# A change to a kernel

A Trainium2 kernel in raw Bass. Each change is traced through the code before it is run; then its result is given, and at the end why.

## The inputs

From the reference program:

~~~python
kernel_name = 'mk_flamingo_gated_d4_seqx_r4_7c7bfb'
~~~

The reference program's inputs, by name, type and shape:

~~~text
x: float32 [4, 512, 256]
ctx_1024: float32 [4, 1024, 256]
mask_BxSxS2_bf1: bool [4, 512, 1024]
g_xattn: float32 [4]
g_ffn: float32 [4]
L0_xattn_wq: float32 [256, 256]
L0_xattn_bq: float32 [256]
L0_xattn_wk: float32 [256, 256]
L0_xattn_bk: float32 [256]
L0_xattn_wv: float32 [256, 256]
L0_xattn_bv: float32 [256]
L0_xattn_wo: float32 [256, 256]
L0_xattn_bo: float32 [256]
L0_ffn_w1: float32 [1024, 256]
L0_ffn_b1: float32 [1024]
L0_ffn_w2: float32 [256, 1024]
L0_ffn_b2: float32 [256]
L1_xattn_Wq: float32 [16, 256, 16]
L1_xattn_bq: float32 [16, 16]
L1_xattn_Wk: float32 [16, 256, 16]
L1_xattn_bk: float32 [16, 16]
L1_xattn_Wv: float32 [16, 256, 16]
L1_xattn_bv: float32 [16, 16]
L1_xattn_Wo: float32 [256, 256]
L1_xattn_bo: float32 [256]
L1_ffn_kernel: bfloat16 [256, 256]
L1_ffn_input_scale: float32 [1]
L1_ffn_kernel_scale: float32 [1]
L1_ffn_bias: bfloat16 [256]
L2_xattn_W: float32 [256, 256]
L2_xattn_b: float32 [256]
L2_ffn_W_r: float32 [256, 256]
L2_ffn_W_k: float32 [256, 256]
L2_ffn_W_v: float32 [256, 256]
L2_ffn_mu_r: float32 [256]
L2_ffn_mu_k: float32 [256]
L3_xattn_Wq: float32 [256, 256]
L3_xattn_bq: float32 [256]
L3_xattn_Wk: float32 [256, 256]
L3_xattn_bk: float32 [256]
L3_xattn_Wv: float32 [256, 256]
L3_xattn_bv: float32 [256]
L3_xattn_Wo: float32 [256, 256]
L3_xattn_bo: float32 [256]
L3_ffn_Wqkv: float32 [6, 256, 3072]
L3_ffn_q_scale: float32 [6, 64]
L3_ffn_k_scale: float32 [6, 64]
L3_ffn_Wo: float32 [6, 1024, 256]
L3_ffn_ln_g: float32 [6, 256]
L3_ffn_ln_b: float32 [6, 256]
L3_ffn_W1: float32 [6, 256, 1364]
L3_ffn_b1: float32 [6, 1364]
L3_ffn_W2: float32 [6, 682, 256]
L3_ffn_b2: float32 [6, 256]
~~~

## The kernel

This version passes the check below. Parts that the changes do not touch are left out, as marked.

~~~python
from contextlib import ExitStack
import numpy as np
import concourse.bass as bass
from concourse import mybir
ALU = mybir.AluOpType
ACT = mybir.ActivationFunctionType
AX = mybir.AxisListType
F32 = mybir.dt.float32
F32R = mybir.dt.float32r
BF16 = mybir.dt.bfloat16
FP8 = mybir.dt.float8e4
U8 = mybir.dt.uint8
I32 = mybir.dt.int32
P = 128
B, S, S2, D = 4, 512, 1024, 256
C = D // P
H = 16
HD = D // H
QT = S // P
KT = S2 // P
G4 = H // 4
FF0 = 1024 // P
PAD = 8
ROW = PAD + S
EPS = 1e-5
MASKED = -1e30
PIECE = S // 4
PAIRS = [(0, 0), (0, 1), (0, 2), (1, 0), (1, 1), (2, 0)]
STACK = len(PAIRS) * HD
DEPTH, LHD, WIN = 6, 64, 64
INNER = H * LHD
HID = int(D * 4 * 2 / 3)
HT = -(-HID // P)
VECS = {}
# ... lines 35 to 44 left out
N_VECS = _n
def bc(ap, axis, n):
    dims = [list(d) for d in ap.ap]
    return bass.AP(ap.tensor, ap.offset, dims[:axis] + [[0, n]] + dims[axis:])
class Order:
    def __init__(self, parts):
        self.parts, self.count, self.nth, self.place, self.now = list(parts), {}, {}, {}, 0
        for i, (stage, u) in enumerate(self.parts):
            assert (stage, u) not in self.nth, (stage, u)
            self.count[stage] = self.count.get(stage, 0) + 1
            self.nth[stage, u] = self.count[stage]
            self.place[stage, u] = i
    def walk(self):
        for self.now, (stage, u) in enumerate(self.parts):
            yield stage, u
    def at(self, stage, u):
        assert self.place[stage, u] <= self.now, (stage, u, self.parts[self.now])
        return self.nth[stage, u]
def plan(order, slots, opens, closes):
    free, held, got, turns = [(s, None) for s in slots], {}, {}, {}
    for p in order.parts:
        for key in opens(p):
            slot, before = free.pop(0)
            turns[slot] = turns.get(slot, 0) + 1
            got[key] = (slot, before, turns[slot])
            held[key] = slot
        for key, signal in closes(p):
            free.append((held.pop(key), signal if isinstance(signal, tuple) else (signal, order.nth[p])))
    assert not held, held
    return got
class Waiting:
    def __init__(self, engine):
        self.engine, self.met = engine, {}
    def wait_ge(self, sem, value):
        if self.met.get(sem.name, 0) < value:
            self.engine.wait_ge(sem, value)
            self.met[sem.name] = value
class Steps:
    def __init__(self, waits, sem):
        self.waits, self.sem, self.n = waits, sem, 0
    def __call__(self, instruction):
        self.n += 1
        instruction.then_inc(self.sem, 1)
    def join(self):
        self.waits.wait_ge(self.sem, self.n)
LAG = 20
UNITS = [(L, b) for L in (0, 1, 3) for b in range(B)]
GROUPS = [(L, b, g) for L, b in UNITS for g in range(G4)]
JOBS = [(kind, m, n) for m in range(C) for kind, n in (("q", 0), ("k", 0), ("k", 1))]
MEANS = [(0, 2), (1, 3), (4, 5, 6, 7)]
def first_order():
    turn = {}
    def put(t, *parts):
        turn.setdefault(t, []).extend(parts)
# ... lines 99 to 122 left out
    def steps(t0, stage, keys, at):
        for t, k in zip(at, keys):
            put(t0 + t, (stage, k))
    def norm(t0, u, at):
        for t, stage in zip(at, ("ln0", "ln1", "ls", "ln2", "ln3")):
            put(t0 + t, (stage, u))
    def project(t0, u, at):
        for j, t in zip((0, 3, 1, 2, 4, 5), at):
            put(t0 + t, ("pj", u + (j,)))
            put(t0 + t + 1, ("pc", u + (j,)))
            put(t0 + t + 2, ("pk", u + (j,)))
    def heads_out(t0, u, at):
        for m, (first, last) in enumerate(at):
            put(t0 + first, ("wp", u + (m,)))
            put(t0 + last, ("wo", u + (m,)))
            put(t0 + last + 1, ("wr", u + (m,)))
    def forward0(t0, b):
        norm(t0, ("f0", b), (41, 43, 44, 46, 47))
        for i in range(FF0):
            put(t0 + 50 + 2 * i, ("f0a", (b, i)))
            if i % 2:
                put(t0 + 51 + 2 * i, ("gl", (b, i // 2)))
        for m in range(C):
            steps(t0 + 66 + 8 * m, "f0p", [(b, m, i) for i in range(3)], (0, 2, 4))
            put(t0 + 72 + 8 * m, ("f0b", (b, m)))
            put(t0 + 73 + 8 * m, ("fr", (b, m)))
# ... lines 149 to 173 left out
    def last_norm(b, at):
        put(at[0], ("kp", b))
        norm(0, ("n", b), at[1:6])
        put(at[6], ("cp", b))
# ... lines 178 to 222 left out
    def place(t):
        late = 3 if t - 1 in gelu_turns else 0
        return sorted(turn[t], key=lambda p: {"E": late, "M": 1}.get(p[0], 2) if t >= 0 else 2)
# ... lines 226 to 229 left out
def first_part(nc, a, at, s):
    tensor, vector, scalar, gpsimd, sync = nc.tensor, nc.vector, nc.scalar, nc.gpsimd, nc.sync
    PE, V, A, G, SP = at.PE, at.V, at.A, at.G, at.SP
    X, gates, vec, sm, psum, tokens = at.X, at.gates, at.vec, at.sm, at.psum, at.tokens
    ident, ident_b, ones_mean = at.ident, at.ident_b, at.ones_mean
    order = first_order()
    S_ = {name: s(name) for name in (
# ... lines 237 to 247 left out
    with ExitStack() as p1:
        def psb(name, shape, dt=F32):
            return p1.enter_context(nc.sbuf_tensor(name, shape, dt))
# ... lines 251 to 274 left out
        q_dram = {u: nc.dram_tensor(f"q_parts{u[0]}{u[1]}", [D, 3, S], BF16).ap() for u in UNITS}
        k_dram = {u: nc.dram_tensor(f"k_parts{u[0]}{u[1]}", [D, 3, S2], BF16).ap() for u in UNITS}
# ... lines 277 to 302 left out
        CLOSES = {"ln1": "ln1_dve", "ln2": "ln2_dve", "ln3": "ln3_dve", "pj": "pj_f", "va": "va_dve", "sh": "sh_dve", "wo": "wo_act", "bP": "bP_act",
                  "f0a": "f0a_dve", "f0b": "f0b_act", "m1": "m1_act", "ep": "ep_act", "v2": "v2_dve", "k2": "k2_relu", "r2": "r2_dve",
                  "r3": "r3_dve"}
        PAIRED = {"M": "M_dve", "E": "E_act"}
        def leaves(p, table):
            return [(p, table[p[0]])] if p[0] in table else []
        def takes(p, table):
            return [p] if p[0] in table else []
        def whole(p):
            stage, u = p
            if stage in ("wp", "wo"):
                return [("wo", u)] if stage == "wp" else []
            if stage in ("f0p", "f0b"):
                return [("f0b", u[:2])] if stage == "f0p" and u[2] == 0 else []
            if stage in ("v2p", "v2"):
                return [("v2", u)] if stage == "v2p" else []
            return takes(p, CLOSES)
        def work_opens(p):
            stage, u = p
            names = {"ln0": [("ln", u, 0)], "ln1": [("ln", u, 1)], "pj": [("f", u)], "r2": [("sg", u)]}
            return names.get(stage, [])
        def work_closes(p):
            stage, u = p
            names = {"ln2": [(("ln", u, i), "ln2_pe") for i in range(2)], "pk": [(("f", u), "pk_pool")],
                     "r3": [(("sg", u), "r3_pool")]}
            return names.get(stage, [])
# ... lines 329 to 335 left out
        def bank(key):
            return psum[:, one[key][0], :]
        def pair(key):
            return psum[:, two[key][0]:two[key][0] + 2, :]
        def buf(key):
            return work[:, works[key][0], :]
        def left(got, key, waits):
            before = got[key][1]
            if before:
                waits.wait_ge(S_[before[0]], before[1])
        first_half = {("E_act", order.nth["E", u]): ("Eh_act", n + 1) for n, u in enumerate(order.halved)}
        def pair_left(key, i):
            before = two[key][1]
            if before:
                before = first_half.get(before, before) if i == 0 else before
                PE.wait_ge(S_[before[0]], before[1])
        at_ = order.at
        norms = [u for stage, u in order.parts if stage == "ln1"]
        def norm_left(L, b):
            if L in (0, 1, 3):
                return "pj_pe", "pj", (L, b, 3)
            return {"f0": ("f0a_pe", "f0a", (b, FF0 - 1)), "f1": ("qa_act", "qa", (b, 1)), "x2": ("ep_pe", "ep", (b, 1, 2)),
                    "f2": ("mx_dve", "mx", (b, 1)), "n": ("cp_dve", "cp", b)}[L]
        def x_after(L, b):
            return {0: None, "f0": ("wr_pool", "wr", (0, b, 1)), 1: ("fr_pool", "fr", (b, 1)), "f1": ("wr_pool", "wr", (1, b, 1)),
                    "x2": ("m1_dve", "m2", (b, 1)), "f2": ("v2_dve", "v2", (b, QT - 1)), 3: ("r3_pool", "r3", (b, 1)),
                    "n": ("wr_pool", "wr", (3, b, 1))}[L]
        group_of = {u: n for n, u in enumerate(GROUPS)}
        unit_of = {u: n for n, u in enumerate(UNITS)}
        STACK_DMAS = 16 * (2 * len(PAIRS) + 1)
        tile_of = lambda u: at_("E", u) - 1
        def ctx_tokens(n, of=cx):
            return [of[:, c, n * S:(n + 1) * S] for c in range(C)]
# ... lines 369 to 769 left out
        def scalar_program():
            for stage, u in order.walk():
                if stage == "ls":
                    A.wait_ge(S_["ln1_dve"], at_("ln1", u))
                    left(works, ("ln", u, 1), A)
                    for c in range(C):
                        ins = scalar.activation(buf(("ln", u, c)), xn[:, c, PAD:ROW], ACT.Square)
                    ins.then_inc(S_["ln1_act"], 1)
                elif stage == "pj":
# ... lines 779 to 908 left out
                elif stage == "k2":
# ... lines 910 to 912 left out
                    A.wait_ge(S_["k2_relu"], at_("k2", u))
                    scalar.activation(kact[:, m, :], kact[:, m, :], ACT.Square).then_inc(S_["k2_act"], 1)
                elif stage == "rx":
                    sg = buf(("sg", u))
# ... lines 917 to 919 left out
                    scalar.activation(sg, sg, ACT.Identity, bias=sm("one")).then_inc(S_["r2_act"], 1)
        def added_left(waits):
            i = order.now
            for st, u in reversed(order.parts[:i]):
                if st in ("wo", "f0b"):
                    done, sem = {"wo": ("wr", "wr_pool"), "f0b": ("fr", "fr_pool")}[st]
                    waits.wait_ge(S_[sem], at_(done, u))
                    break
        def gpsimd_program():
            pool_step = at.pool_step
            for stage, u in order.walk():
# ... lines 931 to 941 left out
                elif stage == "ls":
                    G.wait_ge(S_["ln1_act"], at_("ls", u))
                    sq = [buf(("ln", u, c)) for c in range(C)]
                    gpsimd.tensor_tensor(sq[0], sq[0], sq[1], ALU.add).then_inc(S_["ln1_pool"], 1)
                elif stage == "bS":
                    k = next(i for i, x in enumerate(MEANS) if u in x)
# ... lines 948 to 993 left out
        def sync_program():
            for stage, u in order.walk():
                if stage == "wl":
                    if u in ("L0_att", "L1_att", "L3_att"):
                        L = int(u[1])
# ... lines 999 to 1005 left out
                    elif u in ("L0_o", "L1_o", "L3_o"):
                        L = int(u[1])
# ... lines 1008 to 1095 left out
QW = C * 3 * 4 * LHD
FW = C * 2 * HT * P + HT * D
COLS = 3 * 4 * LHD
STAGED = 512
HALF = LHD // 2
MOVES = 2
def weights_of(d, g, b):
    return d, 1 if b >= B // 2 and g < 2 else 0, g
def last_group(b):
    return 3 - b
def last_order():
    turn = {}
    def put(t, *parts):
        turn.setdefault(t, []).extend(parts)
    def load(t, step, name, chunks):
        for n, j in enumerate(chunks):
            put(t + n * step, ("lq", name + (j,)))
# ... lines 1113 to 1124 left out
    for n, (d, g, b) in enumerate(units):
        for stage, lag in (("qkv", 0), ("mv", 1), ("rot", 1), ("tr", 3), ("sc", 4), ("ex", 4), ("dv", 5), ("pt", 6), ("pv", 7)):
            for tt in range(QT):
                put(4 * n + tt + lag, (stage, (d, g, b, tt)))
# ... lines 1129 to 1131 left out
    for d in range(DEPTH):
        for b in range(B):
# ... lines 1134 to 1138 left out
            elif d == DEPTH - 1 and b == B - 1:
                norm, gates, linear, second = (40, 41, 42, 43, 44, 46, 46), (47, 49, 51), (48, 50, 52), (53, 54, 55)
            for t, stage in zip(norm, ("fo", "fa", "fq", "fb", "fy", "fc", "fd")):
                put(t0 + t, (stage, (d, b)))
            for j in range(HT // 2):
                put(t0 + gates[j], ("hg", (d, b, j)))
                put(t0 + linear[j], ("ha", (d, b, j)), ("hm", (d, b, j)))
            for i, t in enumerate(second):
                put(t0 + t, ("fw", (d, b, i)), *([("fx", (d, b, i - 1))] if i else []))
            if d == DEPTH - 1:
                put(t0 + second[0], ("kb", b))
                put(t0 + second[2] + 1, ("fin", b))
    rank = {st: i for i, st in enumerate(("mv", "sc", "pv", "tr", "fc", "rot", "dv", "ex", "pt", "wx", "fo"))}
    rank.update({"qkv": 30, "wo": 31, "lq": 32})
    def place(t, p):
        if t < 0:
            return 40 if p[0] not in rank else rank[p[0]]
        return rank.get(p[0], 20)
    return Order(p for t in sorted(turn) for p in sorted(turn[t], key=lambda p: place(t, p)))
def last_part(nc, a, at, s):
    tensor, vector, scalar, gpsimd, sync = nc.tensor, nc.vector, nc.scalar, nc.gpsimd, nc.sync
    PE, V, A, G, SP = at.PE, at.V, at.A, at.G, at.SP
    vec, sm, psum, tokens = at.vec, at.sm, at.psum, at.tokens
    ident, ident_b, ones_mean = at.ident, at.ident_b, at.ones_mean
    order = last_order()
    S_ = {name: s(name) for name in (
        "xs_act xs_pool lq_dve lq_pool rt_dve qk_pe qkv_pe sq_act qkv_act qkv_dve rot_dve rot_pool tr_pe tr_act sc_pe sc_dve ex_act "
        "dv_dve pt_pe pt_act pv_pe pv_act pv_dve add_pe add_dve fo_pool fa_pe fa_dve fa_act fa_pool fb_pe fb_dve fb_pool fy_pe fy_dve fc_act fc_dve "
        "hg_pe hg_act ha_pe hm_dve hi_dve hm_pool rest_dve fw_pe fx_dve rt_in zeroed fin_dve written").split()}
    staged_in = [s(f"staged_in{i}") for i in range(2)]
    mixed_in = [s(f"mixed_in{i}") for i in range(MOVES)]
    step = at.step
    with ExitStack() as p2:
        def psb(name, shape, dt=F32):
            return p2.enter_context(nc.sbuf_tensor(name, shape, dt))
        xs_hi, xs_lo = psb("xs_hi", [P, C, 2, S], F32R), psb("xs_lo", [P, C, 2, S], F32R)
        wqkv_hi, wqkv_lo = psb("wqkv_hi", [P, 2, QW], F32R), psb("wqkv_lo", [P, 2, QW], F32R)
        wout_hi, wout_lo = psb("wout_hi", [P, 2, 2 * D], F32R), psb("wout_lo", [P, 2, 2 * D], F32R)
        w12_hi, w12_lo = psb("w12_hi", [P, FW], F32R), psb("w12_lo", [P, FW], F32R)
        staged = psb("staged", [P, 2, STAGED])
        scales = psb("scales", [P, 2, LHD])
        rotary = psb("rotary", [P, 2, 2, QT, 2, LHD])
        band = psb("band_bias", [P, 2, 2, P], BF16)
        keys = psb("keys", [P, 1, C, 9 * WIN])
        vals, mixed = psb("vals", [P, 7, 4, LHD]), psb("mixed_vals", [P, 8, 4, LHD])
        queries = psb("queries", [P, 1, C, P])
        att_hi, att_lo = psb("att_hi", [P, C, S], F32R), psb("att_lo", [P, C, S], F32R)
        xn_hi, xn_lo = psb("xn_hi", [P, C, S], F32R), psb("xn_lo", [P, C, S], F32R)
        hid_hi, hid_lo = psb("hid_hi", [P, HT, S], F32R), psb("hid_lo", [P, HT - 1, S], F32R)
        probs = psb("lprobs", [P, 3, 4, P])
        turned = psb("turned", [P, 2, 4, P])
        work = psb("lwork", [P, 9, S])
        stats = psb("stats", [P, 6, 16])
        small_stats = psb("small_stats", [P, 4, 12])
        minus_half = at.minus_half
        ln_stats = psb("ln_stats", [P, 2, QT])
        back = psb("x_back", [P, C, S])
        ONE = {"qkv": 2, "tr": 1, "pt": 1, "pv": 1, "fa": 1, "fb": 1, "fy": 1}
        LEAVES = {"qkv": ("sq_act", "qkv_act"), "tr": ("tr_act",), "pt": ("pt_act",), "pv": ("pv_dve",),
                  "fa": ("fa_dve",), "fb": ("fb_dve",), "fy": ("fy_dve",)}
        def half_tiles(stage, u):
            j = u[2]
            if stage == "hg":
                return [("gate", u[:2], 2 * j), ("gate", u[:2], 2 * j + 1) if j < HT // 2 - 1 else ("lin", u[:2], HT - 1)]
            return [("lin", u[:2], i) for i in (2 * j, 2 * j + 1) if i < HT - 1]
        def tiles_of(u):
            return 2 * u[2], 2 * u[2] + 1
        def batch_nth(u):
            return B * u[0] + u[1]
        def tile_nth(u, i):
            return HT * batch_nth(u) + i + 1
        def banks_taken(p):
            stage, u = p
            if stage in ("hg", "ha"):
                return half_tiles(stage, u)
            if stage == "fw":
                return [("fw", u[:2], m) for m in range(C) if m == u[2]]
            if stage == "wo":
                return [("wo", u)]
            return [p + (i,) for i in range(ONE.get(stage, 0))]
        def banks_left(p):
            stage, u = p
            if stage == "hg":
                return [(key, "hg_act") for key in half_tiles(stage, u) if key[0] == "gate"]
            if stage == "hm":
                return [(("lin", u[:2], i), ("hm_dve", tile_nth(u, i))) for i in tiles_of(u)]
            if stage == "fx":
                return [(("fw", u[:2], u[2]), "fx_dve")]
            if stage == "wx":
                return [(("wo", u), "add_dve")]
            return [(p + (i,), sem) for i, sem in enumerate(LEAVES.get(stage, ()))]
        one = plan(order, (2, 3, 4, 5, 6, 7), banks_taken, banks_left)
        two = plan(order, (0,), lambda p: [p[1]] if p[0] == "sc" else [], lambda p: [(p[1], "ex_act")] if p[0] == "ex" else [])
        def use(slots, opens, closes):
            return plan(order, range(slots),
                        lambda p: [(k, p[1][:n]) for st, n, end, ks in opens if p[0] == st and p[1][n:] in end for k in ks],
                        lambda p: [((k, p[1][:n]), sem(p[1]) if callable(sem) else sem)
                                   for st, n, end, ks, sem in closes if p[0] == st and p[1][n:] in end for k in ks])
        def remainder(u, i):
            return ("rest_dve", batch_nth(u) + 1) if i == HT - 1 else ("hm_pool", (HT - 1) * batch_nth(u) + i + 1)
        any_ = [()]
        last_use = {weights_of(*p[1][:3]): p[1][:3] for p in order.parts if p[0] == "wo"}
        wqkv_at = plan(order, range(2), lambda p: [p[1][1:4]] if p[0] == "lq" and p[1][0] == "q" and p[1][4] == 0 else [],
                       lambda p: [(w, "qkv_pe") for w, u in last_use.items() if p == ("qkv", u + (QT - 1,))])
        wout_at = plan(order, range(2), lambda p: [p[1][1:4]] if p[0] == "lq" and p[1][0] == "o" else [],
                       lambda p: [(w, "add_pe") for w, u in last_use.items() if p == ("wo", u + (1,))])
        key_at = use(1, [("tr", 3, [(0,)], ["kT"])], [("sc", 3, [(QT - 1,)], ["kT"], "sc_pe")])
        val_at = use(7, [("qkv", 4, any_, ["v"])], [("pv", 4, any_, ["v"], "pv_pe")])
        mix_at = plan(order, range(8),
                      lambda p: [p[1][:3] + (tt,) for tt in range(QT) if tt == p[1][3] + 1 or tt == p[1][3] == 0] if p[0] == "qkv" else [],
                      lambda p: [(p[1], "pv_pe")] if p[0] == "pv" else [])
        qry_at = use(1, [("tr", 4, any_, ["q"])], [("sc", 4, any_, ["q"], "sc_pe")])
        prob_at = use(3, [("ex", 4, any_, ["p"])], [("pt", 4, any_, ["p"], "pt_pe")])
        turn_at = use(2, [("pt", 4, any_, ["t"])], [("pv", 4, any_, ["t"], "pv_pe")])
        def work_opens(p):
            stage, u = p
            if stage == "hg":
                return [("g", u[:2], i) for i in tiles_of(u)]
            return [(k, u) for k in {"qkv": ("sq", "t1", "t2"), "fo": ("n0",), "fa": ("c0", "c1"), "fq": ("n1",)}.get(stage, ())]
        def work_closes(p):
            stage, u = p
            if stage == "hm":
                return [(("g", u[:2], i), remainder(u, i)) for i in tiles_of(u)]
            names = {"rot": (("sq", "rot_dve"), ("t2", "rot_pool")), "tr": (("t1", "tr_pe"),), "fb": (("n0", "fb_pe"), ("n1", "fb_pe")),
                     "fd": (("c0", "fc_dve"), ("c1", "fc_dve"))}
            return [((k, u), sem) for k, sem in names.get(stage, ())]
        work_at = plan(order, range(9), work_opens, work_closes)
        stat_at = use(6, [("qkv", 4, any_, ["norm"])], [("ex", 4, any_, ["norm"], "ex_act")])
        soft_at = use(4, [("sc", 4, any_, ["soft"])], [("dv", 4, any_, ["soft"], "dv_dve")])
        stage_at = plan(order, range(2), lambda p: [p] if p[0] == "lq" else [], lambda p: [(p, "lq_pool")] if p[0] == "lq" else [])
        at_ = order.at
        def left(got, key, waits):
            before = got[key][1]
            if before:
                waits.wait_ge(S_[before[0]], before[1])
        def moved(n):
            tiles = range((n - 1) % MOVES, n, MOVES)
            return sum(32 if k % QT < QT - 1 else 16 for k in tiles)
        def bank(key):
            return psum[:, one[key][0], :]
        def buf(*key):
            return work[:, work_at[key][0], :]
        def stat(name, u):
            return stats[:, stat_at[name, u][0], :]
        def loaded(key, *chunks):
            return max(at_("lq", key + (j,)) for j in chunks)
        def chunk(u):
            kind, j = u[0], u[-1]
            if kind == "f":
                to = [w[:, j * STAGED:(j + 1) * STAGED] for w in (w12_hi, w12_lo)]
                return a["w12"][u[1]][:, j * STAGED:(j + 1) * STAGED], to
            src = a["quads"][u[1], u[3]]
            if kind == "q":
                to = [w[:, wqkv_at[u[1:4]][0], j * STAGED:(j + 1) * STAGED] for w in (wqkv_hi, wqkv_lo)]
                return src[:, j * STAGED:(j + 1) * STAGED], to
            return src[:, QW:QW + 2 * D], [w[:, wout_at[u[1:4]][0], :] for w in (wout_hi, wout_lo)]
        def three(ps, wh, wl, xh, xl, first, last, moving_weights=False):
            pairs = [(xh, wh), (xh, wl), (xl, wh)] if moving_weights else [(wh, xh), (wh, xl), (wl, xh)]
            for n, (l, r) in enumerate(pairs):
                ins = tensor.matmul(ps, l, r, start=first and n == 0, stop=last and n == 2)
            return ins
        def rows(i):
            return min(P, HID - i * P)
        def tok(tt):
            return slice(tt * P, (tt + 1) * P)
        v4 = lambda x, lo=0, hi=LHD: x.rearrange("p (s h d) -> p s h d", s=2, d=LHD)[:, :, :, lo:hi]
        v8 = lambda x: x.rearrange("p (h d) -> p h d", d=LHD)
        wide = lambda ap: ap.rearrange("p (j n) -> p j n", j=2)
        def scores(u):
            b0 = two[u][0]
            return psum[:, b0:b0 + 2, 0:2 * P].rearrange("p e (j n) -> p e j n", j=2)
        def soft(u):
            return small_stats[:, soft_at["soft", u][0], :]
        def window_keys(n, e, pair, w):
            even, odd = (w // 2, 4 + w // 2) if w % 2 == 0 else (w // 2, 5 + w // 2)
            part = keys[64 * e:64 * e + 64, n, pair, even * WIN:(even + 1) * WIN]
            dims = [list(d) for d in part.ap]
            return bass.AP(part.tensor, part.offset, [dims[0], [(odd - even) * WIN, 2], [1, WIN]])
        def tensor_program():
            PE.wait_ge(S_["rt_in"], 16 + 32)
            PE.wait_ge(S_["zeroed"], 1)
            for stage, u in order.walk():
                if stage == "qkv":
                    d, g, b, tt = u
                    w = weights_of(d, g, b)
                    PE.wait_ge(S_["lq_pool"], loaded(("q",) + w, 2))
                    PE.wait_ge(S_["xs_pool"], at_("xs", (d, b)))
                    qk, vp, wh, wl = bank(("qkv", u, 0)), bank(("qkv", u, 1)), wqkv_hi[:, wqkv_at[w][0], :], wqkv_lo[:, wqkv_at[w][0], :]
                    for i, (to, lo, hi, sem) in enumerate(((qk, 0, 512, "qk_pe"), (vp[:, 0:256], 512, COLS, "qkv_pe"))):
                        left(one, ("qkv", u, i), PE)
                        for c in range(C):
                            for n, (x_, w_) in enumerate(((xs_hi, wh), (xs_hi, wl), (xs_lo, wh))):
                                ins = tensor.matmul(to, x_[:, c, b % 2, tok(tt)], w_[:, c * COLS + lo:c * COLS + hi],
                                                    start=c == 0 and n == 0, stop=c == C - 1 and n == 2)
                        ins.then_inc(S_[sem], 1)
                elif stage == "tr":
                    PE.wait_ge(S_["rot_pool"], at_("rot", u))
                    left(one, ("tr", u, 0), PE)
                    t1 = buf("t1", u)
                    for j in range(4):
                        ins = tensor.transpose(bank(("tr", u, 0))[:, tok(j)], t1[:, tok(j)], ident[:, :])
                    ins.then_inc(S_["tr_pe"], 1)
                elif stage == "sc":
                    tt = u[3]
                    PE.wait_ge(S_["tr_act"], at_("tr", u))
                    left(two, u, PE)
                    b0, n, q = two[u][0], key_at["kT", u[:3]][0], queries[:, qry_at["q", u][0], :, :]
# ... lines 1346 to 1356 left out
                    ins.then_inc(S_["sc_pe"], 1)
                elif stage == "pt":
                    PE.wait_ge(S_["dv_dve"], at_("dv", u))
                    left(one, ("pt", u, 0), PE)
                    pr = probs[:, prob_at["p", u][0], :, :]
                    for h in range(4):
                        ins = tensor.transpose(bank(("pt", u, 0))[:, tok(h)], pr[:, h, :], ident[:, :])
                    ins.then_inc(S_["pt_pe"], 1)
                elif stage == "pv":
                    PE.wait_ge(mixed_in[(at_("mv", u) - 1) % MOVES], moved(at_("mv", u)))
                    PE.wait_ge(S_["pt_act"], at_("pt", u))
                    left(one, ("pv", u, 0), PE)
                    va, vm, pt = vals[:, val_at["v", u][0], :, :], mixed[:, mix_at[u][0], :, :], turned[:, turn_at["t", u][0], :, :]
                    for pair in range(2):
                        for w in range(2):
                            for e in range(2):
                                ins = tensor.matmul(bank(("pv", u, 0))[64 * e:64 * e + 64, pair * P + 64 * w:pair * P + 64 * w + 64],
                                                    (va if w else vm)[:, 2 * pair + e, :], pt[:, 2 * pair + e, 64 * w:64 * w + 64],
                                                    start=True, stop=True)
                    ins.then_inc(S_["pv_pe"], 1)
                elif stage == "wo":
                    d, g, b, half = u
                    PE.wait_ge(S_["pv_dve"], at_("pv", (d, g, b, 2 * half + 1)))
                    w = weights_of(d, g, b)
                    PE.wait_ge(S_["lq_pool"], loaded(("o",) + w, 0))
# ... lines 1382 to 1409 left out
                    d, b, j = u
                    PE.wait_ge(S_["lq_pool"], loaded(("f", d), j, j + HT // 2))
                    PE.wait_ge(S_["fc_dve"], at_("fd", (d, b)))
                    for key in half_tiles(stage, u):
                        kind, _, i = key
                        left(one, key, PE)
                        for c in range(C):
                            w0 = c * 2 * HT * P + (2 * i + (kind == "gate")) * P
                            ins = three(bank(key), w12_hi[:, w0:w0 + P], w12_lo[:, w0:w0 + P], xn_hi[:, c, :], xn_lo[:, c, :], c == 0, c == C - 1)
                    ins.then_inc(S_[stage + "_pe"], 1)
                elif stage == "fw":
                    d, b, part = u
                    PE.wait_ge(S_["lq_pool"], loaded(("f", d), HT, HT + 1 + (part > 0)))
                    for m, i in [(m, i) for m in range(C) for i in range(HT)][4 * part:4 * part + 4]:
                        to = bank(("fw", (d, b), m))
                        w0 = C * 2 * HT * P + i * D + m * P
                        if i == 0:
                            left(one, ("fw", (d, b), m), PE)
                        sem, n = remainder(u, i)
                        PE.wait_ge(S_[sem], n)
                        if i < HT - 1:
                            three(to, w12_hi[:, w0:w0 + P], w12_lo[:, w0:w0 + P], hid_hi[:, i, :], hid_lo[:, i, :], i == 0, False)
                        else:
                            both = slice(0, P // 2 + rows(i))
                            tensor.matmul(to, w12_hi[both, w0:w0 + P], hid_hi[both, i, :], start=False, stop=False)
                            tensor.matmul(to, w12_lo[both, w0:w0 + P], hid_hi[both, i, :], start=False, stop=True).then_inc(S_["fw_pe"], 1)
        def vector_program():
            vector.memset(keys[:, :, :, 4 * WIN:5 * WIN], 0.0)
            vector.memset(mixed[:, :, :, :], 0.0)
            vector.memset(hid_hi[:, HT - 1, :].bitcast(F32), 0.0).then_inc(S_["zeroed"], 1)
            for stage, u in order.walk():
                if stage == "lq":
                    slot, _, turn = stage_at["lq", u]
                    if u[0] == "q":
                        left(wqkv_at, u[1:4], V)
                    elif u[0] == "o":
                        left(wout_at, u[1:4], V)
                    elif u[1]:
                        last = (u[1] - 1, B - 1)
                        if u[-1] < 6:
                            V.wait_ge(S_["ha_pe"], at_("ha", last + (u[-1] % (HT // 2),)))
                        else:
                            at_("fw", last + (2,))
                            V.wait_ge(S_["fw_pe"], C * (batch_nth(last) + 1))
                    V.wait_ge(staged_in[slot], 16 * turn)
                    vector.tensor_copy(chunk(u)[1][0], staged[:, slot, :]).then_inc(S_["lq_dve"], 1)
                elif stage == "rt":
                    V.wait_ge(S_["rt_in"], 16 + 32 * at_("rt", u))
                    table = rotary[:, u % 2]
                    vector.tensor_tensor(table[:, 0], table[:, 0], bc(scales[:, :, :], 1, QT), ALU.mult)
                    for lo, of in ((0, HALF), (HALF, 0)):
                        part = table[:, 1, :, :, lo:lo + HALF]
                        ins = vector.tensor_tensor(part, part, bc(scales[:, :, of:of + HALF], 1, QT), ALU.mult)
                    ins.then_inc(S_["rt_dve"], 1)
                elif stage == "qkv":
                    d, g, b, tt = u
                    qk, t1, t2 = bank(("qkv", u, 0)), buf("t1", u), buf("t2", u)
                    V.wait_ge(S_["rt_dve"], at_("rt", d))
                    V.wait_ge(S_["qk_pe"], at_("qkv", u))
                    left(work_at, ("t1", u), V)
                    left(work_at, ("t2", u), V)
                    vector.tensor_tensor(v4(t1), v4(qk), bc(rotary[:, d % 2, 0, tt], 2, 4), ALU.mult)
                    vector.tensor_tensor(v4(t2, 0, HALF), v4(qk, HALF, LHD), bc(rotary[:, d % 2, 1, tt, :, 0:HALF], 2, 4), ALU.mult)
                    vector.tensor_tensor(v4(t2, HALF, LHD), v4(qk, 0, HALF), bc(rotary[:, d % 2, 1, tt, :, HALF:LHD], 2, 4),
                                         ALU.mult).then_inc(S_["qkv_dve"], 1)
                elif stage == "rot":
                    ss = stat("norm", u)[:, 0:8]
                    V.wait_ge(S_["sq_act"], at_("qkv", u))
                    left(stat_at, ("norm", u), V)
                    vector.tensor_reduce(ss, v8(buf("sq", u)), AX.X, ALU.add).then_inc(S_["rot_dve"], 1)
                elif stage == "sc":
                    st, y = soft(u), stat("norm", u)[:, 8:12]
                    V.wait_ge(S_["sc_pe"], at_("sc", u))
                    left(soft_at, ("soft", u), V)
                    top = psum[:, two[u][0], 2 * P:2 * P + 4].rearrange("p (e j) -> p e j", e=2)
                    step(vector.tensor_reduce(top, scores(u), AX.X, ALU.max))
                    step.join()
                    V.wait_ge(S_["rot_pool"], at_("rot", u))
                    by_half = lambda x: x.rearrange("p (j e) -> p e j", e=2)
                    vector.scalar_tensor_tensor(out=by_half(st[:, 4:8]), in0=top, scalar=-1.0,
                                                in1=by_half(y), op0=ALU.mult, op1=ALU.mult).then_inc(S_["sc_dve"], 1)
                elif stage == "dv":
                    pr, rc = probs[:, prob_at["p", u][0], :, :], soft(u)[:, 8:12]
                    V.wait_ge(S_["ex_act"], at_("ex", u))
                    step(vector.reciprocal(rc, soft(u)[:, 0:4]))
                    step.join()
                    vector.tensor_tensor(pr, pr, bc(rc, 2, P), ALU.mult).then_inc(S_["dv_dve"], 1)
                elif stage == "pv":
                    d, g, b, tt = u
                    V.wait_ge(S_["pv_act"], at_("pv", u))
                    vector.tensor_tensor(att_lo[:, :, tok(tt)], wide(bank(("pv", u, 0))[:, 0:2 * P]), att_hi[:, :, tok(tt)].bitcast(F32),
                                         ALU.subtract).then_inc(S_["pv_dve"], 1)
                elif stage == "wx":
                    d, g, b, half = u
                    V.wait_ge(S_["add_pe"], at_("wo", u))
                    V.wait_ge(S_["xs_pool"], at_("xs", (d, b)))
                    x = at.X[:, :, b, PAD + 2 * half * P:PAD + 2 * (half + 1) * P]
                    vector.tensor_tensor(x, wide(bank(("wo", u))), x, ALU.add).then_inc(S_["add_dve"], 1)
                elif stage == "fa":
                    d, b = u
                    V.wait_ge(S_["fa_pe"], at_("fa", u))
                    for c in range(C):
                        left(work_at, (f"c{c}", u), V)
                        ins = vector.tensor_tensor(buf(f"c{c}", u), tokens(b, c, c), bank(("fa", u, 0)), ALU.subtract)
                    ins.then_inc(S_["fa_dve"], 1)
                elif stage == "fb":
                    V.wait_ge(S_["fb_pe"], at_("fb", u))
                    vector.tensor_scalar(ln_stats[:, 0, :], bank(("fb", u, 0))[:, 0:QT], EPS, None, ALU.add).then_inc(S_["fb_dve"], 1)
                elif stage == "fy":
                    V.wait_ge(S_["fy_pe"], at_("fy", u))
                    for c in range(C):
                        xc = buf(f"c{c}", u)
                        ins = vector.scalar_tensor_tensor(out=xc, in0=xc, scalar=vec(f"ln_g{u[0]}", c), in1=bank(("fy", u, 0)),
                                                          op0=ALU.mult, op1=ALU.mult)
                    ins.then_inc(S_["fy_dve"], 1)
                elif stage == "fd":
                    d, b = u
                    V.wait_ge(S_["fc_act"], at_("fc", u))
                    for c in range(C):
                        ins = vector.scalar_tensor_tensor(out=xn_lo[:, c, :], in0=buf(f"c{c}", u), scalar=vec(f"ln_b{d}", c),
                                                          in1=xn_hi[:, c, :].bitcast(F32), op0=ALU.add, op1=ALU.subtract)
                    ins.then_inc(S_["fc_dve"], 1)
                elif stage == "hm":
                    d, b, j = u
                    V.wait_ge(S_["hg_act"], at_("hg", u))
                    V.wait_ge(S_["ha_pe"], at_("ha", u))
                    gated = lambda i: buf("g", (d, b), i)[0:rows(i), :]
                    for i in tiles_of(u):
                        r = rows(i)
                        vector.scalar_tensor_tensor(out=gated(i), in0=bank(("lin", (d, b), i))[0:r, :], scalar=vec(f"b1a{d}", i)[0:r, :],
                                                    in1=gated(i), op0=ALU.add, op1=ALU.mult).then_inc(S_["hm_dve"], 1)
                    if batch_nth(u):
                        V.wait_ge(S_["fw_pe"], C * batch_nth(u))
                    for i in tiles_of(u):
                        r = rows(i)
                        V.wait_ge(S_["hm_dve"], tile_nth(u, i))
                        vector.tensor_copy(hid_hi[0:r, i, :], gated(i)).then_inc(S_["hi_dve"], 1)
                    if i == HT - 1:
                        V.wait_ge(S_["hi_dve"], tile_nth(u, i))
                        vector.tensor_tensor(hid_hi[P // 2:P // 2 + r, i, :], gated(i), hid_hi[0:r, i, :].bitcast(F32),
                                             ALU.subtract).then_inc(S_["rest_dve"], 1)
                elif stage == "fx":
                    d, b, m = u
                    V.wait_ge(S_["fw_pe"], C * batch_nth(u) + m + 1)
                    vector.scalar_tensor_tensor(out=tokens(b, m), in0=bank(("fw", (d, b), m)), scalar=vec(f"b2{d}", m),
                                                in1=tokens(b, m), op0=ALU.add, op1=ALU.add).then_inc(S_["fx_dve"], 1)
                elif stage == "fin":
                    V.wait_ge(at.kept, 16 * C * (B + at_("kb", u)))
                    V.wait_ge(S_["fx_dve"], at_("fx", (DEPTH - 1, u, C - 1)))
                    for c in range(C):
                        vector.scalar_tensor_tensor(out=back[:, c, :], in0=tokens(u, c), scalar=at.gates[:, 7:8], in1=back[:, c, :],
                                                    op0=ALU.mult, op1=ALU.add).then_inc(S_["fin_dve"], 1)
        def scalar_program():
            for stage, u in order.walk():
                if stage == "xs":
                    d, b = u
                    if d:
                        A.wait_ge(S_["fx_dve"], at_("fx", (d - 1, b, C - 1)))
                    if d or b > 1:
                        A.wait_ge(S_["qkv_pe"], at_("qkv", (d, last_group(b - 2), b - 2, QT - 1) if b > 1 else (d - 1, last_group(b + 2), b + 2, QT - 1)))
                    for c in range(C):
                        ins = scalar.activation(xs_hi[:, c, b % 2, :], tokens(b, c, c), ACT.Copy)
                    ins.then_inc(S_["xs_act"], 1)
                elif stage == "qkv":
                    d, g, b, tt = u
                    A.wait_ge(S_["qkv_pe"], at_("qkv", u))
                    left(val_at, ("v", u), A)
                    heads = lambda ap: ap.rearrange("p (h d) -> p h d", h=4)
                    scalar.activation(vals[:, val_at["v", u][0], :, 0:LHD], heads(bank(("qkv", u, 1))[:, 0:256]), ACT.Copy).then_inc(S_["qkv_act"], 1)
                    A.wait_ge(S_["qkv_dve"], at_("qkv", u))
                    left(work_at, ("sq", u), A)
                    scalar.activation(buf("sq", u), bank(("qkv", u, 0)), ACT.Square).then_inc(S_["sq_act"], 1)
                elif stage == "tr":
                    tt, n, ps = u[3], key_at["kT", u[:3]][0], bank(("tr", u, 0))
                    A.wait_ge(S_["tr_pe"], at_("tr", u))
                    if tt == 0:
                        left(key_at, ("kT", u[:3]), A)
                    left(qry_at, ("q", u), A)
                    scalar.activation(queries[:, qry_at["q", u][0], :, :], wide(ps[:, 0:2 * P]), ACT.Copy)
                    for pair in range(2):
                        part = keys[:, n, pair, tt * WIN:(tt + 1) * WIN]
                        dims = [list(x) for x in part.ap]
                        two_windows = bass.AP(part.tensor, part.offset, [dims[0], [5 * WIN, 2], [1, WIN]])
                        ins = scalar.activation(two_windows, ps[:, (2 + pair) * P:(3 + pair) * P].rearrange("p (w n) -> p w n", w=2), ACT.Copy)
                    ins.then_inc(S_["tr_act"], 1)
                elif stage == "ex":
                    st, y, pr = soft(u), stat("norm", u)[:, 8:12], probs[:, prob_at["p", u][0], :, :]
                    A.wait_ge(S_["sc_dve"], at_("sc", u))
                    left(prob_at, ("p", u), A)
                    for h in range(4):
                        ins = scalar.activation(pr[:, h, :], scores(u)[:, h % 2, h // 2, :], ACT.Exp, bias=st[:, 4 + h:5 + h], scale=y[:, h:h + 1],
                                                accum_out=st[:, h:h + 1])
                    ins.then_inc(S_["ex_act"], 1)
                elif stage == "pt":
                    A.wait_ge(S_["pt_pe"], at_("pt", u))
                    left(turn_at, ("t", u), A)
                    scalar.activation(turned[:, turn_at["t", u][0], :, :], bank(("pt", u, 0)).rearrange("p (h n) -> p h n", h=4),
                                      ACT.Copy).then_inc(S_["pt_act"], 1)
                elif stage == "pv":
                    d, g, b, tt = u
                    A.wait_ge(S_["pv_pe"], at_("pv", u))
                    if tt % 2 == 0 and (d, g, b) != (0, 0, 0):
                        A.wait_ge(S_["add_pe"], order.nth["wo", u[:3] + (tt // 2,)] - 2)
                    scalar.activation(att_hi[:, :, tok(tt)], wide(bank(("pv", u, 0))[:, 0:2 * P]), ACT.Copy).then_inc(S_["pv_act"], 1)
                elif stage == "fq":
                    A.wait_ge(S_["fa_dve"], at_("fa", u))
                    left(work_at, ("n1", u), A)
                    for c in range(C):
                        ins = scalar.activation(buf(f"n{c}", u), buf(f"c{c}", u), ACT.Square)
                    ins.then_inc(S_["fa_act"], 1)
                elif stage == "fc":
                    d, b = u
                    A.wait_ge(S_["fy_dve"], at_("fy", u))
                    if batch_nth(u):
                        A.wait_ge(S_["ha_pe"], HT // 2 * batch_nth(u))
                    for c in range(C):
                        ins = scalar.activation(xn_hi[:, c, :], buf(f"c{c}", u), ACT.Identity, bias=vec(f"ln_b{d}", c))
                    ins.then_inc(S_["fc_act"], 1)
                elif stage == "hg":
                    d, b, j = u
                    A.wait_ge(S_["hg_pe"], at_("hg", u))
                    for i, key in zip(tiles_of(u), half_tiles(stage, u)):
                        r, lo = rows(i), P // 2 if i == HT - 1 else 0
                        left(work_at, ("g", (d, b), i), A)
                        ins = scalar.activation(buf("g", (d, b), i)[0:r, :], bank(key)[lo:lo + r, :], ACT.Gelu, bias=vec(f"b1g{d}", i)[lo:lo + r, :])
                    ins.then_inc(S_["hg_act"], 1)
        def gpsimd_program():
            pool_step = at.pool_step
            G.wait_ge(S_["zeroed"], 1)
            for stage, u in order.walk():
# ... lines 1640 to 1649 left out
                elif stage == "rot":
                    t1, t2, st = buf("t1", u), buf("t2", u), stat("norm", u)
                    G.wait_ge(S_["qkv_dve"], at_("qkv", u))
                    gpsimd.tensor_tensor(t1, t1, t2, ALU.add)
                    G.wait_ge(S_["rot_dve"], at_("rot", u))
# ... lines 1655 to 1660 left out
                elif stage == "fo":
                    d, b = u
                    G.wait_ge(S_["add_dve"], at_("wx", (d, last_group(b), b, 1)))
                    left(work_at, ("n0", u), G)
                    gpsimd.tensor_tensor(buf("n0", u), tokens(b, 0, 0), tokens(b, 1, 1), ALU.add).then_inc(S_["fo_pool"], 1)
                elif stage == "fq":
# ... lines 1667 to 1677 left out
        def sync_program():
            sync.dma_start(band[:, :, :, :], a["band"]).then_inc(S_["rt_in"], 16)
            for stage, u in order.walk():
                if stage == "mv":
                    n, tt = at_("mv", u), u[3]
                    came = mixed_in[(n - 1) % MOVES]
                    SP.wait_ge(S_["qkv_act"], at_("qkv", u))
                    if n > MOVES:
                        SP.wait_ge(came, moved(n - MOVES))
# ... lines 1687 to 1697 left out
                elif stage == "rt":
                    if u:
                        SP.wait_ge(S_["rt_dve"], u)
                    if u > 1:
                        SP.wait_ge(S_["qkv_dve"], at_("qkv", (u - 2, 0, B - 1, QT - 1)))
                    sync.dma_start(rotary[:, u % 2], a["rotary"]).then_inc(S_["rt_in"], 16)
                    sync.dma_start(scales[:, :, :], a["qk_scale"][u]).then_inc(S_["rt_in"], 16)
# ... lines 1705 to 1721 left out
def build(nc, a, out):
    ctx = ExitStack()
    with ctx:
        def s(name):
            return ctx.enter_context(nc.semaphore(name))
        def sb(name, shape, dt=F32):
            return ctx.enter_context(nc.sbuf_tensor(name, shape, dt))
        tensor, vector, scalar, gpsimd, sync = nc.tensor, nc.vector, nc.scalar, nc.gpsimd, nc.sync
        at = Shared()
        at.PE, at.V, at.A, at.G, at.SP = (Waiting(e) for e in (tensor, vector, scalar, gpsimd, sync))
        PE, V, A, G, SP = at.PE, at.V, at.A, at.G, at.SP
        at.vector_step, at.pool_step = s("vector_step"), Steps(at.G, s("pool_step"))
        psum = ctx.enter_context(nc.psum_tensor("psum", [P, 8, 512], F32))
        X = sb("x_resid", [P, C, B, ROW])
# ... lines 1736 to 1742 left out
        x_kept = nc.dram_tensor("x_kept", [D, B, S], F32).ap()
        small_at, used = {}, [0]
        def vec(name, i=0):
            return vecs[:, VECS[name] + i:VECS[name] + i + 1]
        def vec2(name):
            return vecs[:, VECS[name]:VECS[name] + 2]
        def new(name, width):
            small_at[name] = used[0]
            used[0] += width
            return small[:, used[0] - width:used[0]]
        def sm(name, i=0):
            return small[:, small_at[name] + i:small_at[name] + i + 1]
        def tokens(b, c, shift=0):
            return X[:, c, b, PAD - shift:ROW - shift]
# ... lines 1757 to 1784 left out
        at.X, at.gates, at.vec, at.sm, at.psum, at.tokens, at.step = X, gates, vec, sm, psum, tokens, step
# ... lines 1786 to 1790 left out
def _layout(x):
    n = x.shape[0] // P
    return np.ascontiguousarray(x.reshape(n, P, -1).transpose(1, 0, 2).reshape(P, -1))
def lay_out(i):
# ... lines 1795 to 1804 left out
    def att(L, wq, wk, wv, wo):
        wop = np.zeros((H, 32, D), np.float32)
        wop[:, :HD] = wo.reshape(H, HD, D)
        a[L] = np.ascontiguousarray(np.concatenate([_layout(wq), _layout(wk), _layout(wv), _layout(wop.reshape(H * 32, D))], 1))
    flat = lambda w: w.transpose(1, 0, 2).reshape(D, D)
    att("L0_att", *(i[f"L0_xattn_w{n}"].T for n in "qkvo"))
    att("L1_att", *(flat(i[f"L1_xattn_W{n}"]) for n in "qkv"), i["L1_xattn_Wo"])
    att("L3_att", *(i[f"L3_xattn_W{n}"].T for n in "qkvo"))
    a["L0_ff"] = np.ascontiguousarray(np.concatenate([_layout(i["L0_ffn_w1"].T), _layout(i["L0_ffn_w2"].T)], 1))
# ... lines 1814 to 1855 left out
    a["band"] = np.ascontiguousarray(np.tile(tiles.transpose(2, 0, 1, 3), (2, 1, 1, 1))).astype(bf16)
# ... lines 1857 to 1872 left out
def kernel(**inputs):
    import concourse.bacc as _bacc
    from concourse.bass_utils import run_bass_kernel_spmd as _run
    nc = _bacc.Bacc("TRN2", target_bir_lowering=False, num_devices=1)
    arrays = {f"in_{k}": v for k, v in lay_out(inputs).items()}
    aps = {k[3:]: nc.dram_tensor(k, v.shape, mybir.dt.from_np(v.dtype), kind="ExternalInput").ap() for k, v in arrays.items()}
    out = nc.dram_tensor("out_xT", (D, B, S), F32, kind="ExternalOutput").ap()
    build(nc, aps, out)
    r = _run(nc, [arrays], core_ids=[0])
    return np.ascontiguousarray(r.results[0]["out_xT"].transpose(1, 2, 0))
~~~

## The check

Each version is built for the chip and then run in the instruction-level simulator with its race detector on. The run must end, and the outputs must be finite and agree with the reference within bounds. A version can fail by a data race, a semaphore race, a deadlock, NaN or inf, wrong values, a read of memory that it has not written, or a refusal by the build. The simulator fills memory that was never written with NaN and refuses most reads of bytes that still belong to an earlier tile. The race detector takes semaphore waits and drains, with what follows from them, as order. Queue order serves between TensorE's matmuls and transposes, except in the row-tile case below; on another engine it does not order a compute instruction's write after an earlier compute instruction's read, whatever the distance. It also counts as data races, when nothing orders them, two engines on one PSUM bank and 32-partition quadrant, reads included; two matmuls from different row tiles of one tiling mode into one bank and quadrant; and two Pool instructions in which different Q7 cores both read or both write the same 16 partitions, the cores being counted from each operand's start partition. A wait on an engine's compute instruction covers its earlier compute instructions. Most reads of SBUF or PSUM bytes last written under another tensor's name are refused, padding included.

## Change 1, to the kernel above

~~~diff
--- before.py
+++ after.py
@@ -1271,6 +1271,8 @@
             before = got[key][1]
             if before:
                 waits.wait_ge(S_[before[0]], before[1])
+                if before[0] == "sq_act":
+                    waits.wait_ge(S_["qkv_dve"], before[1])
         def moved(n):
             tiles = range((n - 1) % MOVES, n, MOVES)
             return sum(32 if k % QT < QT - 1 else 16 for k in tiles)
@@ -1572,13 +1574,13 @@
                     ins.then_inc(S_["xs_act"], 1)
                 elif stage == "qkv":
                     d, g, b, tt = u
+                    A.wait_ge(S_["qk_pe"], at_("qkv", u))
+                    left(work_at, ("sq", u), A)
+                    scalar.activation(buf("sq", u), bank(("qkv", u, 0)), ACT.Square).then_inc(S_["sq_act"], 1)
                     A.wait_ge(S_["qkv_pe"], at_("qkv", u))
                     left(val_at, ("v", u), A)
                     heads = lambda ap: ap.rearrange("p (h d) -> p h d", h=4)
                     scalar.activation(vals[:, val_at["v", u][0], :, 0:LHD], heads(bank(("qkv", u, 1))[:, 0:256]), ACT.Copy).then_inc(S_["qkv_act"], 1)
-                    A.wait_ge(S_["qkv_dve"], at_("qkv", u))
-                    left(work_at, ("sq", u), A)
-                    scalar.activation(buf("sq", u), bank(("qkv", u, 0)), ACT.Square).then_inc(S_["sq_act"], 1)
                 elif stage == "tr":
                     tt, n, ps = u[3], key_at["kT", u[:3]][0], bank(("tr", u, 0))
                     A.wait_ge(S_["tr_pe"], at_("tr", u))
~~~

### Trace

1. The hunks.
- Hunk 1, `left` in `last_part`: where the previous holder's signal is `"sq_act"`, a second wait on `qkv_dve` for the same value `before[1]` is added. It touches the plan `one` (PSUM banks 2 to 7) and the semaphores `sq_act`, `qkv_dve`.
- Hunk 2, ScalarE stage `"qkv"`: the `ACT.Square` from `bank(("qkv", u, 0))` into `buf("sq", u)` moves ahead of the `vals` copy, together with `left(work_at, ("sq", u), A)`. Its wait changes from `qkv_dve` to `qk_pe`. The line `A.wait_ge(S_["qkv_dve"], at_("qkv", u))` is removed.

2. Hunk 1, which releases carry `"sq_act"`. `LEAVES["qkv"] = ("sq_act", "qkv_act")` frees `("qkv", u, 0)` with `("sq_act", order.nth[p])`. Among the other plans, `work_closes` frees `"sq"` with `rot_dve`, and none names `sq_act`. The added wait therefore applies only to `left(one, ..., PE)`. Do the counts agree? `qkv_dve` rises by 1 per `"qkv"` part, on the third `tensor_tensor`, and `sq_act` rises by 1 per part. For trip n both reach n: 1 for the first part, 2 for the second. The values match, so TensorE's next write into that bank follows both readers.

3. Can the added wait hang? VectorE's `qkv_dve` increment n needs `rt_dve`, `qk_pe` n and the releases of `t1` and `t2`, all from the same or earlier parts. Before the change `sq_act` n itself stood behind `qkv_dve` n, so TensorE already depended on that count transitively. No edge is added to the cycle graph.

4. Hunk 2, who writes the bank. TensorE, for `i = 0`, issues `C * 3 = 6` matmuls into `qk`, shape [128, 512] fp32, one whole 2 KiB bank on all four quadrants, then `ins.then_inc(S_["qk_pe"], 1)`. `A.wait_ge(S_["qk_pe"], at_("qkv", u))` covers those writes. The Square reads written data, and ScalarE may read PSUM.

5. Who else reads that bank. VectorE stage `"qkv"`: `qk = bank(("qkv", u, 0))`, `V.wait_ge(S_["qk_pe"], at_("qkv", u))`, then three `tensor_tensor` reads: `v4(qk)`, `v4(qk, HALF, LHD)`, `v4(qk, 0, HALF)`, the last incrementing `qkv_dve`. All span 128 partitions. ScalarE's Square reads the same bank on 128 partitions. Is either ordered after the other?

6. First trip, n = 1. ScalarE waits `qk_pe >= 1`. `left(work_at, ("sq", u), A)` waits on a previous holder's signal, or on nothing where the slot is fresh; the exact part order is in left-out lines of `last_order`. Any such signal comes from a part closed before this one opens, so it cannot follow VectorE's reads of part n. VectorE waits `rt_dve`, `qk_pe >= 1` and the `t1`/`t2` releases, none of which is `sq_act` n. VectorE's only wait on it, `V.wait_ge(S_["sq_act"], at_("qkv", u))`, lies in stage `"rot"` at lag 1, after its three reads. Both engines are released by the same increment, with no order in either direction.

7. Middle and last trips. For any n, ScalarE's earlier waits concern parts placed before `("qkv", u)` in the shared order. VectorE signals those before it reaches its own `"qkv"` reads, and its earlier waits on ScalarE cover only earlier ScalarE instructions. The last trip has the same shape. Hunk 1 acts on TensorE alone and orders the next writer, not the two readers. The removed `qkv_dve` wait was the only line that placed the Square after VectorE's reads.

8. Is read against read a fault? The Trainium skill, "PSUM — Partial Sum Buffer", states that two engines on one bank and quadrant collide, a ScalarE read with a VectorE read included, and that colliding readers mostly receive wrong data. The check counts two engines on one bank and quadrant as a data race, reads included. Here ScalarE and VectorE read one bank, all quadrants, unordered on every trip: a data race.

9. Remaining places. The `vals` copy keeps `A.wait_ge(S_["qkv_pe"], ...)` and `left(val_at, ...)` and reads bank `("qkv", u, 1)`, which `plan` pops as a separate slot; TensorE writing it during the Square is a different bank. The write of `buf("sq", u)` keeps its `left`, and its reader in `"rot"` waits on `sq_act`. The Square's new wait `qk_pe` n precedes `qkv_pe` n on TensorE, so ScalarE's reorder cannot block. No memory is added.

10. Weighing. The build sees the same instructions and operands and should accept them. No hang and no miscounted semaphore appeared in steps 2, 3 and 9. The unordered ScalarE and VectorE reads of bank `("qkv", u, 0)` exist on every schedule from the first `"qkv"` part of `last_part`, since the detector judges by waits. The forecast is a data race reported as a PSUM bank conflict there.

Verdict before the run: it fails with a data race (chance of passing: 4 in 100).

### Result

The version failed with a data race.

~~~text
PsumBankConflict: PSUM bank conflict (core 0): Activation READ(psum) and the earlier DVE READ(psum) both use PSUM bank 2, partitions 0-31, and nothing orders them: the earlier instruction is DVE instruction #1949 and engine Activation is only synchronized with DVE instructions through #1943.
Prior Instruction I-42702 : DVE TensorTensor out=[dt.float32@lwork_set+1056:[[4608, 128], [64, 8], [1, 32]]] in=[dt.float32@psum_set+1024:[[4096, 128], [64, 8], [1, 32]], dt.float32@rotary_set+544:[[2048, 128], [64, 2], [0, 4], [1, 32]]] op=AluOpType.mult  update:S[qkv_dve]++1
Current Instruction I-51944 : ACT Activation wait:S[qk_pe]>=1 out=[dt.float32@lwork_set:[[4608, 128], [1, 512]]] in=[dt.float32@psum_set+1024:[[4096, 128], [1, 512]], 0, 1, 0] func=ActivationFunctionType.Square  update:S[sq_act]++1
~~~

## Trying a fix

Steps 5 to 8 of the trace found this fault. The current instruction is ScalarE's Square, `qk_pe` >= 1; the prior one is VectorE's DVE #1949, the third `tensor_tensor`, incrementing `qkv_dve`. Both read bank 2, and ScalarE is synchronized only through DVE #1943. VectorE must wait on `sq_act`, so the early Square stays.

~~~diff
--- before.py
+++ after.py
@@ -1469,4 +1469,5 @@
                     V.wait_ge(S_["rt_dve"], at_("rt", d))
                     V.wait_ge(S_["qk_pe"], at_("qkv", u))
+                    V.wait_ge(S_["sq_act"], at_("qkv", u))
                     left(work_at, ("t1", u), V)
                     left(work_at, ("t2", u), V)
~~~

All three VectorE reads now follow the Square of the same part. The Square waits only on `qk_pe` and on a slot released by an earlier part, so no cycle should form. The added wait of `left` on `qkv_dve` still holds TensorE back until VectorE has read the bank. The risk is a left-out user that took `sq_act` as proof of VectorE's reads, or claims a bank without `left`; neither is likely. Chance of passing: 88 in 100.

The patched version passed the check.

The pass confirms the added `sq_act` wait; the patched version was not run on a chip. It cures the fault and keeps both hunks, giving up VectorE's start directly on `qk_pe`. "VectorE must wait on `sq_act`" is too strong: a ScalarE wait on `qkv_dve` before the Square would order the readers too, at the cost of its early start. Hunk 1 was never tested alone. The forecast's "neither is likely" guessed at left-out lines.

## Why change 1 failed

The rule that decides is the check's, and the Trainium skill, "PSUM — Partial Sum Buffer", agrees: two engines on one PSUM bank and quadrant need an order, reads included. Before the change, ScalarE's wait on `qkv_dve` kept the Square behind VectorE's reads.

A chip would be harmed too wherever the two reads overlap. By that page, overlapping reads raise `PSUM_COLLISION` and mostly return wrong data. The same increment of `qk_pe` can release both readers once their other waits are met, so overlap is likely (not run on a chip).

The trace in hindsight. Steps 5 to 8 decided it, and the message bears them out for the first trip, the one that it reports.

Step 6 left open which slots the first part holds, since lines of `last_order` are left out. The message settles it: bank 2, with the Square writing at the start of `lwork_set`, slot 0. The absence of a hang, argued in steps 3 and 9, is borne out for the patched version, which keeps both hunks and ran to its end.

To carry over. When the wait in front of a PSUM access is changed, list the other engines' reads and writes of that bank and quadrant and check that each is still ordered against the access. An extra wait for the bank's next writer does not supply that order.
